# Two attention layers with feed-forward and mixture-of-experts stages over sixteen blocks

A Trainium2 kernel in raw Bass, and a series of changes to it. Each change is traced through the code, then its result is given.

The kernel passes sixteen blocks of 512 tokens through feed-forward, attention and mixture-of-experts stages, with several blocks in flight at once. `timeline()` gives every step a position. `Timeline.close` deals the steps in `SIDE_EVENTS` onto three PSUM side banks and sorts the steps into one instruction order per engine, each shifted by `LAG`. The tensor engine fills banks, the scalar and vector engines empty them, the pool engine does elementwise work in SBUF, and the sync engine issues the DMAs. Semaphores order the engines: `side_full` and `side_read` count fills and reads of each side bank, and named semaphores such as `ffn_done`, `exp_done` and `sm_read` cover the rest.

## The inputs

The reference program's inputs, by name, type and shape:

~~~text
L0_attn_hidden_states: float32 [16, 512, 128]
L0_attn_Wq: float32 [128, 128]
L0_attn_bq: float32 [128]
L0_attn_Wk: float32 [128, 128]
L0_attn_bk: float32 [128]
L0_attn_Wv: float32 [128, 128]
L0_attn_bv: float32 [128]
L0_attn_Wo: float32 [128, 128]
L0_attn_bo: float32 [128]
L0_attn_ln_w: float32 [128]
L0_attn_ln_b: float32 [128]
L0_ffn_W: float32 [128, 128]
L0_ffn_b: float32 [128]
L0_ffn_V_r: float32 [128, 32]
L0_ffn_C: float32 [128, 32]
L1_attn_Wq: float32 [128, 128]
L1_attn_bq: float32 [128]
L1_attn_Wk: float32 [128, 128]
L1_attn_bk: float32 [128]
L1_attn_Wv: float32 [128, 128]
L1_attn_bv: float32 [128]
L1_attn_Wo: float32 [128, 128]
L1_attn_bo: float32 [128]
L1_attn_src_blocks: int32 [3]
L1_attn_tgt_blocks: int32 [3]
L1_ffn_gate_w: float32 [8, 128]
L1_ffn_w1: float32 [8, 128, 128]
L1_ffn_w2: float32 [8, 128, 128]
L1_ffn_w3: float32 [8, 128, 128]
L1_ffn_w1s: float32 [1, 128, 128]
L1_ffn_w2s: float32 [1, 128, 128]
L1_ffn_w3s: float32 [1, 128, 128]
~~~

## The kernel

This version passes the check below. Parts that the changes do not touch are left out, as marked.

~~~python
from contextlib import ExitStack
import numpy as np
import concourse.bass as bass
from concourse import mybir
F32 = mybir.dt.float32
F32R = mybir.dt.float32r
I32 = mybir.dt.int32
U32 = mybir.dt.uint32
ALU = mybir.AluOpType
ACT = mybir.ActivationFunctionType
AX_X = mybir.AxisListType.X
P = 128
NB = 16
S = 512
TC = S // P
NH = 16
HD = P // NH
NG = 4
ROWS = 32
NE = 8
EX = NE + 1
HALF = S // 2
MASK_BLOCK = 64
NJ = S // MASK_BLOCK
TOKENS_OF_BLOCK = MASK_BLOCK // NH
EPS = 1e-5
RSQRT_GUESS = float(0x5F3759DF)
ADD0 = 3 * HD
VW = HD + 1
NX = 5
QUADS = 3
B_ST = 0
B_SM = 2
B_UT = 4
B_SIDE, SIDES = 5, 3
WIN = 8
TURN = 12 * WIN
SM_AT = (0, 1, 2, 3, 5, 6, 8, 9)
JOB = 10
UNIT = 1.75
S1_AT = (0, 8, 24, 40)
S2_AT = (48, 64, 80, 88)
S2_MAX_AT = (31, 42, 63, 73)
L1_AT = (16, 32, 56, 72)
L1_MAX_AT = (0, 10, 21, 52)
SIDE_EVENTS = frozenset("ffn_xt ffn_y p0_xt p0_qkv p0_op turn state rows o_t o_y m_xt m_logits m_gt m_gu m_down "
                        "p1_xt p1_qkv p1_op".split())
HOP = 0.8
LAG = {
    "act": {n: HOP for n in "st ffn_xt p0_xt p1_xt o_t m_xt p0_op p1_op state m_gt m_gu".split()},
    "dve": {**{n: HOP for n in "sm ffn_y p0_qkv p1_qkv turn rows o_y m_logits m_down m_probs".split()},
            "m_gu": 2 * HOP},
    "pool": {**{n: HOP for n in "ffn_stats p0_stats p1_stats m_stats p0_sums p0_hi p1_hi m_index".split()},
             "turn": 2 * HOP},
    "sp": {"m_gt": 2 * HOP, "p1_values": HOP},
    "pe": {},
}
class Timeline:
    def __init__(self):
        self.marks = []
    def at(self, pos, name, *args):
        self.marks.append((pos, len(self.marks), name, args))
    def close(self):
        self.no, self.use, count, numbered = {}, {}, {}, []
        ends, uses, moved = [-1e9] * SIDES, [0] * SIDES, {}
        marks = sorted(self.marks, key=lambda m: m[:2], reverse=True)
        def put_back(mark):
            at = len(marks)
            while at and marks[at - 1][:2] < mark[:2]:
                at -= 1
            marks.insert(at, mark)
        while marks:
            pos, i, name, args = marks.pop()
            key = (name,) + args
            if name in SIDE_EVENTS:
                half = moved.get(key[:-1]) if name == "m_down" and args[-1] else None
                if half is not None:
                    bank, first = half
                    if pos < first + 0.7:
                        put_back((first + 0.7, i, name, args))
                        continue
                else:
                    bank = min(range(SIDES), key=lambda k: ends[k])
                    if pos < ends[bank] + 0.15:
                        put_back((ends[bank] + 0.15, i, name, args))
                        continue
                    self.use[key] = bank, uses[bank]
                    uses[bank] += 1
                    if name == "m_down":
                        moved[key[:-1]] = bank, pos
                ends[bank] = pos + (1e6 if name == "m_down" and half is None else 0) + \
                    max(LAG[e].get(name, 0) for e in ("act", "dve"))
            n = count[name] = count.get(name, -1) + 1
            self.no[key] = n
            numbered.append((pos, i, name, args, n))
        self.order = {e: sorted(numbered, key=lambda m: (m[0] + lag.get(m[2], 0), m[1])) for e, lag in LAG.items()}
        return self
def window(t, start, kind, b, g):
    for i in range(WIN):
        t.at(start + i, "st", kind, b, g, i)
    for kc in range(TC):
        t.at(start + 2 * kc + 3.3, "pv", kind, b, g, kc)
    t.at(start + 10.2, "uts", kind, b, g)
    t.at(start + 11.2, "turn", kind, b, g)
    if kind == "S1":
        t.at(start + 14.2, "state", b, g)
def max_job(t, start, kind, b, g):
    seen = [0, 0]
    for slot in SM_AT:
        half = (start + slot + 1) % 2
        t.at(start + slot + 0.01, "sm", kind, b, g, half, seen[half])
        seen[half] += 1
    t.at(start + JOB + 0.6, "mx", kind, b, g)
    t.at(start + JOB + 1.2, "rows", kind, b, g)
def ffn_events(t, start, b, k):
    t.at(start, "ffn_stats", b, k)
    t.at(start + 1.4, "ffn_xt", b, k)
    t.at(start + 2.4, "ffn_bias", b, k)
    t.at(start + 4.2, "ffn_y", b, k)
def moe_events(t, start, units, b, k):
    t.at(start, "m_stats", b, k)
    t.at(start + 1.4, "m_xt", b, k)
    t.at(start + 3.8, "m_logits", b, k)
    t.at(start + 5.2, "m_probs", b, k)
    t.at(start + 7, "m_index", b, k)
    t.at(start + 9.2, "m_gt", b, k)
    for e in range(EX):
        t.at(units + 2 * UNIT * e - 2, "m_xe", b, k, e)
        for h in range(2):
            t.at(units + UNIT * (2 * e + h) + 0.5, "m_gu", b, k, e, h)
    for tc in range(TC):
        for part in range(2):
            t.at(units + 2 * UNIT * EX + 1.4 + 2 * tc + part, "m_down", b, k, tc, part)
def moe_length():
    return 2 * UNIT * EX + 10
def timeline():
    t = Timeline()
    for b in range(NB):
        t0 = b * TURN
        t.at(t0 - 60, "load", b)
        ffn_events(t, t0 - 37, b, 0)
        p = t0 - 30.5
        t.at(p, "p0_stats", b)
        t.at(p + 1.4, "p0_xt", b)
        t.at(p + 4, "p0_res", b)
        for tc in range(TC):
            t.at(p + 4.6 + tc, "p0_qkv", b, tc)
        t.at(p + 9.4, "p0_squares", b)
        t.at(p + 11.5, "p0_sums", b)
        for i in range(2):
            t.at(p + 17 + i, "p0_hi", b, i)
        for g, at in enumerate((-11, -9, -5, 2)):
            for i in range(2):
                t.at(t0 + at + i + 0.4, "p0_op", b, g, i)
        for g in range(NG):
            window(t, t0 + S1_AT[g], "S1", b, g)
            window(t, t0 + S2_AT[g], "S2", b, g)
            max_job(t, t0 + S2_MAX_AT[g], "S2", b, g)
            window(t, t0 + 2 * TURN + L1_AT[g], "L1", b, g)
            max_job(t, t0 + 2 * TURN + L1_MAX_AT[g], "L1", b, g)
        o = t0 + TURN + 5
        t.at(o + 0.4, "o_t", b, 0)
        t.at(o + 1.9, "o_y", b, 0)
        ffn_events(t, o + 3.2, b, 1)
        moe_events(t, o + 8.5, t0 + TURN + 30, b, 0)
        p = t0 + TURN + 72
        t.at(p, "p1_stats", b)
        t.at(p + 1.4, "p1_xt", b)
        t.at(p + 2.4, "p1_res", b)
        for tc in range(TC):
            t.at(p + 4.2 + tc, "p1_qkv", b, tc)
        t.at(p + 8, "p1_values", b)
        for i in range(2):
            t.at(p + 8.2 + i, "p1_hi", b, i)
            for n in range(TC):
                t.at(p + 11.4 + 4 * i + n, "p1_op", b, n, i)
        o = t0 + 2 * TURN + 85
        t.at(o + 0.4, "o_t", b, 1)
        t.at(o + 1.9, "o_y", b, 1)
        if b < NB - 2:
            units = t0 + 3 * TURN + 72
            moe_events(t, t0 + 3 * TURN + 54, units, b, 1)
        else:
            units = o + (17 if b == NB - 1 else 27)
            moe_events(t, o + 3.2, units, b, 1)
        t.at(units + moe_length(), "store", b)
    return t.close()
def signals(nc, ctx, names):
    return {n: ctx.enter_context(nc.semaphore(n)) for n in names.split()}
def build(nc, x, ffn_wT, ffn_vT, ffn_cT, ffn_b, wqkv0, bqkv0, wo0, bo0, lnw, lnb,
          wqkv1, bqkv1, wo1, bo1, src, tgt, gateT, w13, w2, ident, consts, out):
    line = timeline()
    order, no, use = line.order, line.no, line.use
    with ExitStack() as ctx:
        def sb(name, shape, dt=F32):
            return ctx.enter_context(nc.sbuf_tensor(name, shape, dt))
        ps = ctx.enter_context(nc.psum_tensor("ps", [P, 8, 512], F32))
        gates_dram = [nc.dram_tensor(f"gates_dram{i}", [EX * S], F32).ap() for i in range(2)]
        id_sb = sb("id_sb", [P, P])
        con = sb("con", [P, 25])
        weff = sb("weff", [P, P])
        wqkv = [sb(f"wqkv_{i}", [P, 3 * P]) for i in range(2)]
        bqkv = [sb(f"bqkv_{i}", [P, 3 * P]) for i in range(2)]
        wo = [sb(f"wo_{i}", [P, P]) for i in range(2)]
        bo = [sb(f"bo_{i}", [P, P]) for i in range(2)]
        bffn = sb("bffn", [P, P])
        gate_w = sb("gate_w", [P, NE])
        w13_sb = sb("w13_sb", [P, EX, 2, P])
        w2_sb = sb("w2_sb", [P, EX, P])
        maskb = sb("maskb", [P, NJ])
        X = [sb(f"X{i}", [P, TC, P]) for i in range(NX)]
        xT_a = sb("xT_a", [P, S])
        xT_b = sb("xT_b", [P, S])
        xT_m = [sb(f"xT_m{i}", [P, S]) for i in range(2)]
        O = [sb(f"O{i}", [P, TC, P]) for i in range(2)]
        OT = xT_b
# ... lines 217 to 236 left out
        G = sb("G", [P, EX * S])
        gT = sb("gT", [EX, S])
        xe = [sb(f"xe{i}", [P, S]) for i in range(2)]
        th = [sb(f"th{i}", [P, HALF]) for i in range(2)]
        hid = sb("hid", [P, EX, S])
        lg = sb("lg", [P, TC, NE])
        lmax = sb("lmax", [P, TC])
# ... lines 244 to 248 left out
        pick = [sb(f"pick{i}", [P, TC, NE]) for i in range(2)]
        gate = sb("gate", [P, TC, EX])
        loaded = ctx.enter_context(nc.semaphore("loaded"))
        zeroed = ctx.enter_context(nc.semaphore("zeroed"))
        prep = ctx.enter_context(nc.semaphore("prep"))
        weff_psum = ctx.enter_context(nc.semaphore("weff_psum"))
        folded = ctx.enter_context(nc.semaphore("folded"))
# ... lines 256 to 273 left out
        with nc.Block() as setup:
            @setup.sync
            def _(sp):
                for dst, source in loads:
                    sp.dma_start(dst, source).then_inc(loaded, 16)
                sp.wait_ge(loaded, 16 * len(loads))
            @setup.gpsimd
            def _(pool):
                zero = [stack0[0][:], stack0[1][:], qstack[:], mx[:], v_tok[:],
                        v_sb[0][0][:], v_sb[0][1][:], v_sb[1][0][:], v_sb[1][1][:]]
                for t in zero:
                    nc.gpsimd.memset(t, 0.0).then_inc(zeroed, 1)
                pool.wait_ge(zeroed, len(zero))
                ones = [stack0[0][:, :, ADD0:ADD0 + 1], v_tok[:, :, :, HD:HD + 1]]
                ones += [v[:, 0:TC * NH * VW].rearrange("p (x e) -> p x e", e=VW)[:, :, HD:HD + 1] for v in v_sb[0]]
# ... lines 289 to 291 left out
            def _(pe):
                pe.wait_ge(loaded, 16 * len(loads))
                nc.tensor.matmul(ps[:, 0, 0:P], vT, cT, start=True, stop=True).then_inc(weff_psum, 1)
                pe.wait_ge(prep, 5)
                nc.tensor.matmul(ps[:, 1, 0:P], cmat, weff[:], start=True, stop=True)
# ... lines 297 to 305 left out
            def _(dve):
                n = [0]
                def link(ins):
                    n[0] += 1
                    ins.then_inc(prep, 1)
                    dve.wait_ge(prep, n[0])
                scale = float(HD) ** -0.5
                dve.wait_ge(loaded, 16 * len(loads))
                link(nc.vector.tensor_scalar(cmat, id_sb[:], -1.0 / P, None, ALU.add))
                link(nc.vector.tensor_scalar(scaled, wqkv[0][:], lnw_sb, None, ALU.mult))
# ... lines 316 to 344 left out
        x_loaded = [ctx.enter_context(nc.semaphore(f"x_loaded{i}")) for i in range(2)]
        stored = [ctx.enter_context(nc.semaphore(f"stored{i}")) for i in range(2)]
        side_full = [ctx.enter_context(nc.semaphore(f"side_full{i}")) for i in range(SIDES)]
        side_read = [ctx.enter_context(nc.semaphore(f"side_read{i}")) for i in range(SIDES)]
        gates_in = [ctx.enter_context(nc.semaphore(f"gates_in{i}")) for i in range(3)]
# ... lines 350 to 359 left out
        def side_bank(key):
            return ps[:, B_SIDE + use[key][0], :]
        def filled(key):
            return side_full[use[key][0]], use[key][1] + 1
        def read(key):
            return side_read[use[key][0]], use[key][1] + 1
        def full_signal(key):
            return side_full[use[key][0]]
        def read_signal(key):
            return side_read[use[key][0]]
        def tok(b):
            return X[b % NX]
        def window_no(kind, b, g):
            return no[("uts", kind, b, g)]
        def job_no(kind, b, g):
            return no[("mx", kind, b, g)]
        def run_no(b, k):
            return no[("m_stats", b, k)]
        def layer(kind):
            return 1 if kind == "L1" else 0
        def values_of(kind, b):
            return v_sb[layer(kind)][b % 2]
        def x_ready(b, k):
            if k == 0:
                return x_loaded[b % 2], 16 * (b // 2 + 1)
            return sem["o_added"], no[("o_y", b, 0)] + 1
        def moe_x_ready(b, k):
            if k == 0:
                return sem["ffn_done"], no[("ffn_y", b, 1)] + 1
            return sem["o_added"], no[("o_y", b, 1)] + 1
        gu_of = {no[key]: key for key in use if key[0] == "m_gu"}
        def play(engine, steps):
            for _, _, name, args, n in order[engine]:
                if name in steps:
                    steps[name](n, *args)
        block = ctx.enter_context(nc.Block())
        @block.sync
        def _(sp):
            def load(n, b):
                if b >= NX:
                    sp.wait_ge(stored[(b - NX) % 2], 16 * ((b - NX) // 2 + 1))
                sp.dma_start(tok(b)[:], x_dram[b]).then_inc(x_loaded[b % 2], 16)
            def m_gt(n, b, k):
                sp.wait_ge(*read(("m_gt", b, k)))
                sp.dma_start(gates_dram[n % 2].rearrange("(e s) -> e s", e=EX), gT[:]).then_inc(sem["gates_out"], 16)
                sp.wait_ge(sem["gates_out"], 16 * (n + 1))
                if n:
                    sp.wait_ge(sem["m_xe"], EX * n)
                for c in range(3):
                    cols = slice(c * 3 * S, (c + 1) * 3 * S)
                    sp.dma_start(G[:, cols], gates_dram[n % 2][cols].partition_broadcast(P)).then_inc(gates_in[c], 16)
            def p1_values(n, b):
                sp.wait_ge(*read(("p1_qkv", b, TC - 1)))
                v = v_sb[1][b % 2][:, 0:TC * NH * VW].rearrange("p (k g x) -> p k g x", k=TC, g=NG)
                source = v_tok[:].rearrange("p (k q) c e -> p k q (c e)", q=NG)
                for g in range(NG):
                    for q in range(NG):
                        sp.dma_start(v[ROWS * q:ROWS * (q + 1), :, g, :],
                                     source[ROWS * g:ROWS * (g + 1), :, q, :]).then_inc(sem["v_moved"], 16)
            def store(n, b):
                sp.wait_ge(*read(("m_down", b, 1, TC - 1, 0)))
                sp.dma_start(out_dram[b], tok(b)[:]).then_inc(stored[b % 2], 16)
            play("sp", dict(load=load, m_gt=m_gt, p1_values=p1_values, store=store))
            for i in range(2):
                sp.wait_ge(stored[i], 16 * (NB // 2))
        @block.tensor
        def _(pe):
            def take_side(key):
                if use[key][1]:
                    pe.wait_ge(side_read[use[key][0]], use[key][1])
                return side_bank(key)
            def turn_chunks(key, blocks):
                bank = take_side(key)
                for i, t in enumerate(blocks):
                    ins = nc.tensor.transpose(bank[:, i * P:(i + 1) * P], t, id_sb[:])
                ins.then_inc(full_signal(key), 1)
            def project(key, xT, weight, width):
                bank = take_side(key)
                for tc in range(TC):
                    ins = nc.tensor.matmul(bank[:, tc * width:(tc + 1) * width], xT[:, tc * P:(tc + 1) * P], weight,
                                           start=True, stop=True)
                ins.then_inc(full_signal(key), 1)
            def token_chunks(b):
                return [tok(b)[:, tc, :] for tc in range(TC)]
            def ffn_xt(n, b, k):
                pe.wait_ge(*x_ready(b, k))
                turn_chunks(("ffn_xt", b, k), token_chunks(b))
            def ffn_y(n, b, k):
                pe.wait_ge(*read(("ffn_xt", b, k)))
                project(("ffn_y", b, k), xT_a, weff[:], P)
            def p0_xt(n, b):
                pe.wait_ge(sem["ffn_done"], no[("ffn_y", b, 0)] + 1)
                turn_chunks(("p0_xt", b), token_chunks(b))
            def p1_xt(n, b):
                pe.wait_ge(*read(("m_down", b, 0, TC - 1, 0)))
                turn_chunks(("p1_xt", b), token_chunks(b))
            def qkv(key, xT, a, tc):
                bank = take_side(key)
                nc.tensor.matmul(bank[:, 0:3 * P], xT[:, tc * P:(tc + 1) * P], wqkv[a][:],
                                 start=True, stop=True).then_inc(full_signal(key), 1)
            def p0_qkv(n, b, tc):
                pe.wait_ge(*read(("p0_xt", b)))
                qkv(("p0_qkv", b, tc), xT_a, 0, tc)
            def p1_qkv(n, b, tc):
                pe.wait_ge(*read(("p1_xt", b)))
                qkv(("p1_qkv", b, tc), xT_b, 1, tc)
            def p0_op(n, b, g, i):
                pe.wait_ge(sem["p0_lo"], 2 * b + i + 1)
                turn_chunks(("p0_op", b, g, i),
                            [stack0[i][:, tc * NH + NG * g:tc * NH + NG * (g + 1), :] for tc in range(TC)])
            def p1_op(n, b, c, i):
                pe.wait_ge(sem["p1_lo"], 2 * b + i + 1)
                turn_chunks(("p1_op", b, c, i), [stack1[i][:, TC * h:TC * (h + 1), :] for h in range(NG * c, NG * c + NG)])
            def st(n, kind, b, g, i):
                a = layer(kind)
                if i == 0 and kind == "S1":
                    pe.wait_ge(*read(("p0_op", b, g, 1)))
                elif i == 0:
                    pe.wait_ge(sem["rows_added"], job_no(kind, b, g) + 1)
                if n:
                    pe.wait_ge(sem["exp_done"], n)
                for h in range(2):
                    j, kc = 2 * (i % 2) + h, i // 2
                    rows = slice(ROWS * j, ROWS * (j + 1))
                    nc.tensor.matmul(ps[:, B_ST + h, :],
                                     kT[a][rows, g * S + kc * P:g * S + (kc + 1) * P], qT[a][rows, g * S:(g + 1) * S],
                                     start=True, stop=True).then_inc(sem["st_ready"], 1)
            def pv(n, kind, b, g, kc):
                w = window_no(kind, b, g)
                v = values_of(kind, b)
                if kc == 0:
                    if kind == "S1":
                        pe.wait_ge(*read(("p0_qkv", b, TC - 1)))
                    if kind == "L1":
                        pe.wait_ge(sem["v_moved"], 16 * 16 * (b + 1))
                    if w:
                        pe.wait_ge(sem["ut_copied"], w)
                pe.wait_ge(sem["exp_done"], 2 * (n + 1))
                for j in range(NG):
                    at = (kc * NH + NG * g + j) * VW
                    ins = nc.tensor.matmul(ps[ROWS * j:ROWS * (j + 1), B_UT, :], v[:, at:at + ROWS],
                                           probs[:, n % QUADS, j, :], start=(kc == 0), stop=(kc == TC - 1))
                ins.then_inc(sem["pv_done"], 1)
            def turn(n, kind, b, g):
                pe.wait_ge(sem["ut_copied"], n + 1)
                turn_chunks(("turn", kind, b, g), [uts[:, tc * P:(tc + 1) * P] for tc in range(TC)])
            def state(n, b, g):
                pe.wait_ge(sem["state_lo"], n + 1)
                turn_chunks(("state", b, g), [qstack[:, NG * tc:NG * (tc + 1), :] for tc in range(TC)])
            def sm(n, kind, b, g, half, tc):
                a = layer(kind)
                if n % (2 * TC) == 0 and a == 0:
                    pe.wait_ge(*read(("state", b, g)))
                elif n % (2 * TC) == 0:
                    pe.wait_ge(*read(("p1_op", b, TC - 1, 0)))
                    pe.wait_ge(*read(("p1_op", b, TC - 1, 1)))
                if n:
                    pe.wait_ge(sem["sm_read"], n)
                for h in range(2):
                    j = 2 * half + h
                    rows = slice(ROWS * j, ROWS * (j + 1))
                    nc.tensor.matmul(ps[:, B_SM + h, :], qT[a][rows, g * S + tc * P:g * S + (tc + 1) * P],
                                     kT[a][rows, g * S:(g + 1) * S], start=True, stop=True).then_inc(sem["sm_ready"], 1)
            def rows(n, kind, b, g):
                pe.wait_ge(sem["mx_ready"], n + 1)
                turn_chunks(("rows", kind, b, g), [mx[:, NG * tc:NG * (tc + 1), :] for tc in range(TC)])
            def o_t(n, b, a):
                pe.wait_ge(o_part[a], NG * (b + 1))
                turn_chunks(("o_t", b, a), [O[a][:, tc, :] for tc in range(TC)])
            def o_y(n, b, a):
                pe.wait_ge(*read(("o_t", b, a)))
                project(("o_y", b, a), OT, wo[a][:], P)
            def m_xt(n, b, k):
                pe.wait_ge(*moe_x_ready(b, k))
                turn_chunks(("m_xt", b, k), token_chunks(b))
            def m_logits(n, b, k):
                pe.wait_ge(*read(("m_xt", b, k)))
                project(("m_logits", b, k), xT_m[n % 2], gate_w[:], NE)
            def m_gt(n, b, k):
                pe.wait_ge(sem["m_gated"], n + 1)
                bank = take_side(("m_gt", b, k))
                for tc in range(TC):
                    ins = nc.tensor.transpose(bank[0:EX, tc * P:(tc + 1) * P], gate[:, tc, :], id_sb[:])
                ins.then_inc(full_signal(("m_gt", b, k)), 1)
            def m_gu(n, b, k, e, h):
                run, key = run_no(b, k), ("m_gu", b, k, e, h)
                if h == 0:
                    pe.wait_ge(sem["m_xe"], EX * run + e + 1)
                bank = take_side(key)
                source = xe[(EX * run + e) % 2][:, HALF * h:HALF * (h + 1)]
                for i in range(2):
                    ins = nc.tensor.matmul(bank[:, HALF * i:HALF * (i + 1)], w13_sb[:, e, i, :], source,
                                           start=True, stop=True)
                ins.then_inc(full_signal(key), 1)
            def m_down(n, b, k, tc, part):
                key = ("m_down", b, k, tc, 0)
                if part == 0:
                    pe.wait_ge(*read(("m_gu", b, k, NE, tc // 2)))
                    take_side(key)
                for e in ((0, 1, 2, 3, 4), (5, 6, 7, 8))[part]:
                    ins = nc.tensor.matmul(side_bank(key)[:, 0:P], hid[:, e, tc * P:(tc + 1) * P], w2_sb[:, e, :],
                                           start=(e == 0), stop=(e == EX - 1))
                if part == 1:
                    ins.then_inc(full_signal(key), 1)
            play("pe", dict(ffn_xt=ffn_xt, ffn_y=ffn_y, p0_xt=p0_xt, p0_qkv=p0_qkv, p0_op=p0_op, st=st, pv=pv, turn=turn,
                      state=state, sm=sm, rows=rows, o_t=o_t, o_y=o_y, m_xt=m_xt, m_logits=m_logits, m_gt=m_gt,
                      m_gu=m_gu, m_down=m_down, p1_xt=p1_xt, p1_qkv=p1_qkv, p1_op=p1_op))
        @block.scalar
        def _(act):
            def copy_out(key, dst):
                act.wait_ge(*filled(key))
                nc.scalar.activation(dst, side_bank(key), ACT.Copy).then_inc(read_signal(key), 1)
            def ffn_xt(n, b, k):
                copy_out(("ffn_xt", b, k), xT_a[:])
            def p0_xt(n, b):
                copy_out(("p0_xt", b), xT_a[:])
            def p1_xt(n, b):
                copy_out(("p1_xt", b), xT_b[:])
            def o_t(n, b, a):
                copy_out(("o_t", b, a), OT[:])
            def m_xt(n, b, k):
                if n >= 2:
                    act.wait_ge(sem["m_xe"], EX * (n - 1))
                copy_out(("m_xt", b, k), xT_m[n % 2][:])
            def p0_op(n, b, g, i):
                copy_out(("p0_op", b, g, i), (kT, qT)[i][0][:, g * S:(g + 1) * S])
            def p1_op(n, b, c, i):
                key = ("p1_op", b, c, i)
                dst = (kT, qT)[i][1][:].rearrange("p (g c t) -> p c g t", g=NG, c=NH)[:, NG * c:NG * (c + 1), :, :]
                act.wait_ge(*filled(key))
                nc.scalar.activation(dst, side_bank(key).rearrange("p (c g t) -> p c g t", c=NG, g=NG),
                                     ACT.Copy).then_inc(read_signal(key), 1)
            def st(n, kind, b, g, i):
                quad = n // 2
                if n % 2 == 0 and quad >= QUADS:
                    act.wait_ge(sem["pv_done"], quad - QUADS + 1)
                j = 2 * (n % 2)
                act.wait_ge(sem["st_ready"], 2 * (n + 1))
                nc.scalar.activation(probs[:, quad % QUADS, j:j + 2, :], ps[:, B_ST:B_ST + 2, :],
                                     ACT.Exp).then_inc(sem["exp_done"], 1)
            def uts_copy(n, kind, b, g):
                act.wait_ge(sem["pv_done"], TC * (n + 1))
                dst, source = uts[:], ps[:, B_UT, :]
                if kind == "L1":
                    dst = dst.rearrange("p (t c) -> p c t", c=NH)
                    source = source.rearrange("p (c t) -> p c t", c=NH)
                nc.scalar.activation(dst, source, ACT.Copy).then_inc(sem["ut_copied"], 1)
            def state(n, b, g):
                copy_out(("state", b, g), qT[0][:, g * S:(g + 1) * S])
            def m_probs(n, b, k):
                act.wait_ge(sem["m_shifted"], n + 1)
                nc.scalar.activation(el[:], el[:], ACT.Exp).then_inc(sem["m_exped"], 1)
            def m_gt(n, b, k):
                key = ("m_gt", b, k)
                act.wait_ge(*filled(key))
                if n:
                    act.wait_ge(sem["gates_out"], 16 * n)
                nc.scalar.activation(gT[:], side_bank(key)[0:EX, :], ACT.Copy).then_inc(read_signal(key), 1)
            def m_gu(n, b, k, e, h):
                key = ("m_gu", b, k, e, h)
                act.wait_ge(*filled(key))
                if n >= 2:
                    act.wait_ge(*read(gu_of[n - 2]))
                nc.scalar.activation(th[n % 2][:], side_bank(key)[:, 0:HALF], ACT.Tanh,
                                     scale=0.5).then_inc(sem["m_tanh"], 1)
            play("act", dict(ffn_xt=ffn_xt, p0_xt=p0_xt, p1_xt=p1_xt, o_t=o_t, m_xt=m_xt, p0_op=p0_op, p1_op=p1_op, st=st,
                      uts=uts_copy, state=state, m_probs=m_probs, m_gt=m_gt, m_gu=m_gu))
        @block.vector
        def _(dve):
            steps = [0]
            def link(ins):
                steps[0] += 1
                ins.then_inc(sem["dve_step"], 1)
                dve.wait_ge(sem["dve_step"], steps[0])
            def guess(y, v):
                return nc.vector.tensor_scalar(y.bitcast(I32), v.bitcast(I32), -0.5, RSQRT_GUESS, ALU.mult, ALU.add)
            def moments(b, mv):
                for tc in range(TC):
                    ins = nc.vector.bn_stats(stats[:, tc, :], tok(b)[:, tc, :])
                link(ins)
                for tc in range(TC):
                    ins = nc.vector.bn_aggr(mv[:, tc, :], stats[:, tc, :])
                link(ins)
            def norm_input(b, mv, nt, signal):
                moments(b, mv)
                link(nc.vector.tensor_scalar(nt[:, 0, :], mv[:, :, 1], EPS, None, ALU.add))
                guess(nt[:, 1, :], nt[:, 0, :]).then_inc(signal, 1)
            def ffn_stats(n, b, k):
                dve.wait_ge(*x_ready(b, k))
                norm_input(b, f_mv, f_n, sem["ffn_var"])
            def ffn_y(n, b, k):
                key = ("ffn_y", b, k)
                dve.wait_ge(sem["ffn_r"], n + 1)
# ... lines 653 to 663 left out
            def p0_stats(n, b):
                dve.wait_ge(sem["ffn_done"], no[("ffn_y", b, 0)] + 1)
                moments(b, p0_mv)
                nc.vector.tensor_scalar(p0_n[:, 0, 0:TC], p0_mv[:, :, 1], EPS, None, ALU.add)
                link(nc.vector.tensor_scalar(p0_n[:, 0, TC:2 * TC], p0_mv[:, :, 1], 1.0 + EPS, EPS * EPS,
                                             ALU.mult, ALU.add))
                guess(p0_n[:, 1, :], p0_n[:, 0, :]).then_inc(sem["p0_var"], 1)
            def qkv(key, a, tc, r, v_dst):
# ... lines 672 to 675 left out
                nc.vector.scalar_tensor_tensor(out=v_dst, in0=bank[:, 2 * P:3 * P].rearrange("p (h d) -> p h d", d=HD),
                                               scalar=r, in1=bqkv[a][:, 2 * P:3 * P].rearrange("p (h d) -> p h d", d=HD),
                                               op0=ALU.mult, op1=ALU.add).then_inc(read_signal(key), 1)
            def p0_qkv(n, b, tc):
                if tc == 0:
                    dve.wait_ge(sem["p0_r"], b + 1)
                v = v_sb[0][b % 2][:, 0:TC * NH * VW].rearrange("p (k h e) -> p k h e", k=TC, h=NH)
                qkv(("p0_qkv", b, tc), 0, tc, p0_n[:, 1, TC + tc:TC + tc + 1], v[:, tc, :, 0:HD])
            def p0_sums(n, b):
                dve.wait_ge(sem["p0_squared"], b + 1)
                link(nc.vector.tensor_reduce(norm[:, 0, :].rearrange("p (x w) -> p x w", w=2),
                                             stack0[0][:, :, 0:2 * HD].rearrange("p x (w d) -> p x w d", d=HD),
                                             AX_X, ALU.add))
                link(nc.vector.tensor_scalar(norm[:, 0, :], norm[:, 0, :], 1e-24, None, ALU.max))
                guess(norm[:, 1, :], norm[:, 0, :]).then_inc(sem["p0_summed"], 1)
            def heads0(i):
                return stack0[i][:].rearrange("p (c h) e -> p c h e", c=TC)
            def heads1(i):
                return stack1[i][:].rearrange("p (h c) e -> p c h e", c=TC)
            def source_of(a, i):
                off = P if i == 0 else 0
                return qk[a][:, :, off:off + P].rearrange("p c (h d) -> p c h d", d=HD)
            def p0_hi(n, b, i):
                dve.wait_ge(sem["p0_unit"], b + 1)
                nc.vector.tensor_copy(heads0(i)[:, :, :, 0:HD].bitcast(F32R), source_of(0, i)).then_inc(sem["p0_hi"], 1)
            def p1_stats(n, b):
                dve.wait_ge(*read(("m_down", b, 0, TC - 1, 0)))
                norm_input(b, p1_mv, p1_n, sem["p1_var"])
            def p1_qkv(n, b, tc):
                if tc == 0:
                    dve.wait_ge(sem["p1_r"], b + 1)
                    if b:
                        dve.wait_ge(sem["v_moved"], 16 * 16 * b)
                qkv(("p1_qkv", b, tc), 1, tc, p1_n[:, 1, tc:tc + 1], v_tok[:, :, tc, 0:HD])
            def p1_hi(n, b, i):
                if i == 0:
                    dve.wait_ge(*read(("p1_qkv", b, TC - 1)))
                nc.vector.tensor_copy(heads1(i)[:, :, :, 0:HD].bitcast(F32R), source_of(1, i)).then_inc(sem["p1_hi"], 1)
            def turn(n, kind, b, g):
                key = ("turn", kind, b, g)
                bank = side_bank(key).rearrange("p (x e) -> p x e", e=ROWS)
# ... lines 717 to 719 left out
                if kind == "S1":
                    nc.vector.tensor_tensor(st8[:], bank[:, :, 0:HD], inv, ALU.mult).then_inc(read_signal(key), 1)
                    dve.wait_ge(*read(key))
                    nc.vector.tensor_copy(qstack[:, :, 0:HD].bitcast(F32R), st8[:]).then_inc(sem["state_hi"], 1)
# ... lines 724 to 732 left out
            def sm(n, kind, b, g, half, tc):
                dve.wait_ge(sem["sm_ready"], 2 * (n + 1))
                nc.vector.tensor_reduce(negmax[job_no(kind, b, g) % 2][:, tc, 2 * half:2 * half + 2],
                                        ps[:, B_SM:B_SM + 2, :], AX_X, ALU.max, negate=True).then_inc(sem["sm_read"], 1)
            def mx_fill(n, kind, b, g):
                dve.wait_ge(sem["sm_read"], 2 * TC * (n + 1))
                nc.vector.tensor_copy(mx[:, :, ADD0:ROWS],
                                      negmax[n % 2][:].rearrange("p c j -> p (c j)").unsqueeze(2)
                                      .to_broadcast([P, TC * NG, ROWS - ADD0])).then_inc(sem["mx_ready"], 1)
            def rows(n, kind, b, g):
                key = ("rows", kind, b, g)
                target = qT[layer(kind)][:, g * S:(g + 1) * S]
                dve.wait_ge(*filled(key))
                nc.vector.tensor_tensor(target, side_bank(key), target.bitcast(F32), ALU.add).then_inc(read_signal(key), 1)
                dve.wait_ge(*read(key))
                dve.sem_inc(sem["rows_added"], 1)
# ... lines 749 to 756 left out
            def m_stats(n, b, k):
                dve.wait_ge(*moe_x_ready(b, k))
                norm_input(b, m_mv, m_n, sem["m_var"])
# ... lines 760 to 770 left out
            def m_probs(n, b, k):
                dve.wait_ge(sem["m_exped"], n + 1)
                link(nc.vector.tensor_reduce(lmax[:], el[:], AX_X, ALU.add))
                link(nc.vector.reciprocal(lmax[:], lmax[:]))
                link(nc.vector.tensor_tensor(pr[:], el[:], lmax[:].unsqueeze(2).to_broadcast([P, TC, NE]), ALU.mult))
            def m_index(n, b, k):
# ... lines 777 to 787 left out
                ins.then_inc(sem["m_indexed"], 1)
            def m_gu(n, b, k, e, h):
                key = ("m_gu", b, k, e, h)
                dve.wait_ge(sem["m_tanh"], n + 1)
                link(nc.vector.scalar_tensor_tensor(out=th[n % 2][:], in0=th[n % 2][:], scalar=1.0,
                                                    in1=side_bank(key)[:, 0:HALF], op0=ALU.add, op1=ALU.mult))
                nc.vector.tensor_tensor(hid[:, e, HALF * h:HALF * (h + 1)], side_bank(key)[:, HALF:S], th[n % 2][:],
                                        ALU.mult).then_inc(read_signal(key), 1)
            def m_down(n, b, k, tc, part):
                if part == 0:
                    return
# ... lines 799 to 806 left out
        def _(pool):
            steps = [0]
            def link(ins):
                steps[0] += 1
                ins.then_inc(sem["pool_step"], 1)
                pool.wait_ge(sem["pool_step"], steps[0])
# ... lines 813 to 822 left out
            def wide(tile):
                return tile[:].unsqueeze(1).to_broadcast([P, TC, P])
            def per_token(tile):
                return tile.unsqueeze(2).to_broadcast([P, TC, P])
            def ffn_stats(n, b, k):
                pool.wait_ge(sem["ffn_var"], n + 1)
                newton(f_n).then_inc(sem["ffn_r"], 1)
            def ffn_bias(n, b, k):
                pool.wait_ge(*filled(("ffn_xt", b, k)))
                nc.gpsimd.tensor_tensor(tok(b)[:], tok(b)[:], wide(bffn), ALU.add).then_inc(sem["ffn_biased"], 1)
            def p0_stats(n, b):
                pool.wait_ge(sem["p0_var"], b + 1)
                newton(p0_n).then_inc(sem["p0_r"], 1)
            def p0_res(n, b):
                pool.wait_ge(sem["p0_r"], b + 1)
                pool.wait_ge(*filled(("p0_xt", b)))
                nc.gpsimd.tensor_tensor(p0_m[:, 0, :], p0_mv[:, :, 0], p0_n[:, 1, 0:TC], ALU.mult)
                link(nc.gpsimd.tensor_scalar(p0_m[:, 1, :], p0_n[:, 1, 0:TC], 1.0, None, ALU.add))
# ... lines 841 to 843 left out
            def qk_heads(a, i):
                off = P if i == 0 else 0
                return qk[a][:, :, off:off + P].rearrange("p c (h d) -> p c h d", d=HD)
            def heads0(i):
                return stack0[i][:].rearrange("p (c h) e -> p c h e", c=TC)
            def heads1(i):
                return stack1[i][:].rearrange("p (h c) e -> p c h e", c=TC)
            def p0_squares(n, b):
                pool.wait_ge(*read(("p0_qkv", b, TC - 1)))
                for i in range(2):
                    ins = nc.gpsimd.tensor_tensor(heads0(0)[:, :, :, HD * i:HD * (i + 1)], qk_heads(0, i), qk_heads(0, i),
                                                  ALU.mult)
                ins.then_inc(sem["p0_squared"], 1)
# ... lines 857 to 864 left out
            def low_parts(stacked, source, i, signal):
                lo, dup = (HD, 2 * HD) if i == 0 else (2 * HD, HD)
                nc.gpsimd.tensor_tensor(stacked[:, :, :, lo:lo + HD].bitcast(F32R), source, stacked[:, :, :, 0:HD],
                                        ALU.subtract)
                nc.gpsimd.tensor_copy(stacked[:, :, :, dup:dup + HD], stacked[:, :, :, 0:HD]).then_inc(signal, 1)
            def p0_hi(n, b, i):
                pool.wait_ge(sem["p0_hi"], n + 1)
                low_parts(heads0(i), qk_heads(0, i), i, sem["p0_lo"])
            def p1_stats(n, b):
                pool.wait_ge(sem["p1_var"], b + 1)
                newton(p1_n).then_inc(sem["p1_r"], 1)
            def p1_res(n, b):
                pool.wait_ge(*filled(("p1_xt", b)))
                nc.gpsimd.tensor_tensor(tok(b)[:], tok(b)[:], wide(bo[1]), ALU.add).then_inc(sem["p1_res"], 1)
            def p1_hi(n, b, i):
                pool.wait_ge(sem["p1_hi"], n + 1)
                low_parts(heads1(i), qk_heads(1, i), i, sem["p1_lo"])
            def turn(n, kind, b, g):
                if kind == "S1":
                    m = no[("state", b, g)]
# ... lines 885 to 888 left out
            def m_stats(n, b, k):
                pool.wait_ge(sem["m_var"], n + 1)
                newton(m_n).then_inc(sem["m_r"], 1)
            def m_index(n, b, k):
# ... lines 893 to 897 left out
                nc.gpsimd.tensor_tensor(gate[:, :, 0:NE], pick[0][:], r.to_broadcast([P, TC, NE]),
                                        ALU.mult).then_inc(sem["m_gated"], 1)
            def m_xe(n, b, k, e):
                run = run_no(b, k)
                if e == 0:
# ... lines 903 to 907 left out
                nc.gpsimd.tensor_tensor(xe[n % 2][:], xT_m[run % 2][:], G[:, e * S:(e + 1) * S],
                                        ALU.mult).then_inc(sem["m_xe"], 1)
            play("pool", dict(ffn_stats=ffn_stats, ffn_bias=ffn_bias, p0_stats=p0_stats, p0_res=p0_res, p0_squares=p0_squares,
                      p0_sums=p0_sums, p0_hi=p0_hi, p1_stats=p1_stats, p1_res=p1_res, p1_hi=p1_hi, turn=turn,
                      m_stats=m_stats, m_index=m_index, m_xe=m_xe))
def kernel(**inputs):
# ... lines 914 to 916 left out
    def cat(*ws):
        return np.ascontiguousarray(np.concatenate(ws, axis=-1))
# ... lines 919 to 925 left out
    consts = np.concatenate([static, own[:, None] == blocks, np.tile(blocks, (P, 1)), own[:, None]], 1)
# ... lines 927 to 942 left out
    args = {k: nc.dram_tensor(f"in_{k}", v.shape, mybir.dt.from_np(v.dtype), kind="ExternalInput").ap()
            for k, v in arrays.items()}
    shape = arrays["x"].shape
    args["out"] = nc.dram_tensor("out_0", shape, F32, kind="ExternalOutput").ap()
# ... lines 947 to 950 left out
~~~

## The check

Each version is built for the chip and then run in the instruction-level simulator with its race detector on. The run must end, and the outputs must be finite and agree with the reference within bounds. A version can fail by a data race (a PSUM bank conflict among them), a semaphore race, a deadlock, NaN or inf, wrong values, a read of memory that it has not written, or a refusal by the build. The simulator fills memory that was never written with NaN and refuses most reads of bytes that still belong to an earlier tile.

## Change 1, to the kernel above

~~~diff
--- before.py
+++ after.py
@@ -43,8 +43,16 @@
 S2_MAX_AT = (31, 42, 63, 73)
 L1_AT = (16, 32, 56, 72)
 L1_MAX_AT = (0, 10, 21, 52)
+LAST = (NB - 1) * TURN
+L1_END = {NB - 2: tuple(LAST + TURN + i for i in (10, 20, 30, 40)), NB - 1: tuple(LAST + TURN + i for i in (90, 100, 110, 120))}
+L1_MAX_END = 14
+UNIT_END = 1.1
+OUT1_END = {NB - 2: LAST + TURN + 52, NB - 1: LAST + TURN + 132}
+MOE0_END = LAST + TURN + 24
+P1_END = LAST + TURN + 55
+MOE1_END = {NB - 3: LAST + TURN + 54, NB - 2: LAST + TURN + 84, NB - 1: LAST + TURN + 149}
 SIDE_EVENTS = frozenset("ffn_xt ffn_y p0_xt p0_qkv p0_op turn state rows o_t o_y m_xt m_logits m_gt m_gu m_down "
-                        "p1_xt p1_qkv p1_op".split())
+                        "p1_xt p1_qkv p1_op warm".split())
 HOP = 0.8
 LAG = {
     "act": {n: HOP for n in "st ffn_xt p0_xt p1_xt o_t m_xt p0_op p1_op state m_gt m_gu".split()},
@@ -85,6 +93,10 @@
                         put_back((ends[bank] + 0.15, i, name, args))
                         continue
                     self.use[key] = bank, uses[bank]
+                    if name == "warm":
+                        ends[bank] = pos + 0.3
+                        numbered.append((pos, i, name, args, count.setdefault(name, 0)))
+                        continue
                     uses[bank] += 1
                     if name == "m_down":
                         moved[key[:-1]] = bank, pos
@@ -98,6 +110,8 @@
 def window(t, start, kind, b, g):
     for i in range(WIN):
         t.at(start + i, "st", kind, b, g, i)
+        if b == 0 and kind != "L1" or b == 1 and kind == "S1" or b == NB - 1 and kind == "L1":
+            t.at(start + i + 0.5, "warm", kind, b, g, i)
     for kc in range(TC):
         t.at(start + 2 * kc + 3.3, "pv", kind, b, g, kc)
     t.at(start + 10.2, "uts", kind, b, g)
@@ -117,7 +131,7 @@
     t.at(start + 1.4, "ffn_xt", b, k)
     t.at(start + 2.4, "ffn_bias", b, k)
     t.at(start + 4.2, "ffn_y", b, k)
-def moe_events(t, start, units, b, k):
+def moe_events(t, start, units, unit, b, k):
     t.at(start, "m_stats", b, k)
     t.at(start + 1.4, "m_xt", b, k)
     t.at(start + 3.8, "m_logits", b, k)
@@ -125,14 +139,13 @@
     t.at(start + 7, "m_index", b, k)
     t.at(start + 9.2, "m_gt", b, k)
     for e in range(EX):
-        t.at(units + 2 * UNIT * e - 2, "m_xe", b, k, e)
+        t.at(units + 2 * unit * e - 2, "m_xe", b, k, e)
         for h in range(2):
-            t.at(units + UNIT * (2 * e + h) + 0.5, "m_gu", b, k, e, h)
+            t.at(units + unit * (2 * e + h) + 0.5, "m_gu", b, k, e, h)
     for tc in range(TC):
         for part in range(2):
-            t.at(units + 2 * UNIT * EX + 1.4 + 2 * tc + part, "m_down", b, k, tc, part)
-def moe_length():
-    return 2 * UNIT * EX + 10
+            t.at(units + 2 * unit * EX + 1.4 + 2 * tc + part, "m_down", b, k, tc, part)
+    return units + 2 * unit * EX + 10
 def timeline():
     t = Timeline()
     for b in range(NB):
@@ -156,14 +169,19 @@
             window(t, t0 + S1_AT[g], "S1", b, g)
             window(t, t0 + S2_AT[g], "S2", b, g)
             max_job(t, t0 + S2_MAX_AT[g], "S2", b, g)
-            window(t, t0 + 2 * TURN + L1_AT[g], "L1", b, g)
-            max_job(t, t0 + 2 * TURN + L1_MAX_AT[g], "L1", b, g)
+            at = L1_END[b][g] if b in L1_END else t0 + 2 * TURN + L1_AT[g]
+            window(t, at, "L1", b, g)
+            max_job(t, at - L1_MAX_END if b in L1_END else t0 + 2 * TURN + L1_MAX_AT[g], "L1", b, g)
         o = t0 + TURN + 5
         t.at(o + 0.4, "o_t", b, 0)
         t.at(o + 1.9, "o_y", b, 0)
         ffn_events(t, o + 3.2, b, 1)
-        moe_events(t, o + 8.5, t0 + TURN + 30, b, 0)
         p = t0 + TURN + 72
+        if b < NB - 1:
+            moe_events(t, o + 8.5, t0 + TURN + 30, UNIT, b, 0)
+        else:
+            moe_events(t, o + 8.5, MOE0_END, UNIT_END, b, 0)
+            p = P1_END
         t.at(p, "p1_stats", b)
         t.at(p + 1.4, "p1_xt", b)
         t.at(p + 2.4, "p1_res", b)
@@ -174,16 +192,15 @@
             t.at(p + 8.2 + i, "p1_hi", b, i)
             for n in range(TC):
                 t.at(p + 11.4 + 4 * i + n, "p1_op", b, n, i)
-        o = t0 + 2 * TURN + 85
+        o = OUT1_END.get(b, t0 + 2 * TURN + 85)
         t.at(o + 0.4, "o_t", b, 1)
         t.at(o + 1.9, "o_y", b, 1)
-        if b < NB - 2:
-            units = t0 + 3 * TURN + 72
-            moe_events(t, t0 + 3 * TURN + 54, units, b, 1)
+        if b < NB - 3:
+            end = moe_events(t, t0 + 3 * TURN + 54, t0 + 3 * TURN + 72, UNIT, b, 1)
         else:
-            units = o + (17 if b == NB - 1 else 27)
-            moe_events(t, o + 3.2, units, b, 1)
-        t.at(units + moe_length(), "store", b)
+            units = MOE1_END[b]
+            end = moe_events(t, max(o + 3.2, units - 16), units, UNIT_END, b, 1)
+        t.at(end, "store", b)
     return t.close()
 def signals(nc, ctx, names):
     return {n: ctx.enter_context(nc.semaphore(n)) for n in names.split()}
@@ -428,6 +445,9 @@
                 if use[key][1]:
                     pe.wait_ge(side_read[use[key][0]], use[key][1])
                 return side_bank(key)
+            def warm(n, kind, b, g, i):
+                nc.tensor.matmul(take_side(("warm", kind, b, g, i))[:, 0:HALF], id_sb[:], w13_sb[:, 0, :, :],
+                                 start=True, stop=True)
             def turn_chunks(key, blocks):
                 bank = take_side(key)
                 for i, t in enumerate(blocks):
@@ -561,7 +581,7 @@
                                            start=(e == 0), stop=(e == EX - 1))
                 if part == 1:
                     ins.then_inc(full_signal(key), 1)
-            play("pe", dict(ffn_xt=ffn_xt, ffn_y=ffn_y, p0_xt=p0_xt, p0_qkv=p0_qkv, p0_op=p0_op, st=st, pv=pv, turn=turn,
+            play("pe", dict(warm=warm, ffn_xt=ffn_xt, ffn_y=ffn_y, p0_xt=p0_xt, p0_qkv=p0_qkv, p0_op=p0_op, st=st, pv=pv, turn=turn,
                       state=state, sm=sm, rows=rows, o_t=o_t, o_y=o_y, m_xt=m_xt, m_logits=m_logits, m_gt=m_gt,
                       m_gu=m_gu, m_down=m_down, p1_xt=p1_xt, p1_qkv=p1_qkv, p1_op=p1_op))
         @block.scalar
~~~

The change adds signal-free `warm` matmuls into side banks during selected windows and gives the last blocks an earlier, tighter schedule of L1 windows, layer-1 projection and MoE runs. Two things are to be checked: whether each `warm` write falls only on a bank whose last contents were read, with `side_full` and `side_read` counts unchanged, and whether every `m_down` read of `hid` precedes the next run's `m_gu` writes.

In `close`, a `warm` mark takes the bank with the smallest `ends`, stores `self.use[key] = bank, uses[bank]` and reaches `continue` before `uses[bank] += 1`. `take_side` then waits until `side_read` has counted every earlier real use of that bank, so the write follows the last read. The next real use has the same number, and the tensor engine plays it later; matmuls complete in program order (the Trainium skill, "TensorE: Matmul & The Clock Gate"), so it overwrites its columns before signalling. An `m_down` bank between its two parts has `ends` raised by `1e6`, so no `warm` enters it. Without a `then_inc`, both counts stay.

In positions after `LAST`, the last `m_down` and the next run's first `m_gu` stand at 111.9 and 120.5, 148.2 and 150.5, 178.2 and 180.5, 208.2 and 245.5. The vector write of `hid` needs `m_tanh`, hence the new `m_gu` matmul, which the tensor engine completes after the older `m_down` matmuls. Their reads of `hid` are over by then. Block 14's last `p1_op`, at 90.4, and block 15's, at 169.4, also precede the first `sm` that waits for them, at 92.01 and 172.01.

Verdict: it passes the check.

Result: the version passed the check.

## Change 2, to the kernel above

~~~diff
--- before.py
+++ after.py
@@ -1,3 +1,4 @@
+import heapq
 from contextlib import ExitStack
 import numpy as np
 import concourse.bass as bass
@@ -59,30 +60,24 @@
     def __init__(self):
         self.marks = []
     def at(self, pos, name, *args):
-        self.marks.append((pos, len(self.marks), name, args))
+        heapq.heappush(self.marks, (pos, len(self.marks), name, args))
     def close(self):
         self.no, self.use, count, numbered = {}, {}, {}, []
         ends, uses, moved = [-1e9] * SIDES, [0] * SIDES, {}
-        marks = sorted(self.marks, key=lambda m: m[:2], reverse=True)
-        def put_back(mark):
-            at = len(marks)
-            while at and marks[at - 1][:2] < mark[:2]:
-                at -= 1
-            marks.insert(at, mark)
-        while marks:
-            pos, i, name, args = marks.pop()
+        while self.marks:
+            pos, i, name, args = heapq.heappop(self.marks)
             key = (name,) + args
             if name in SIDE_EVENTS:
                 half = moved.get(key[:-1]) if name == "m_down" and args[-1] else None
                 if half is not None:
                     bank, first = half
                     if pos < first + 0.7:
-                        put_back((first + 0.7, i, name, args))
+                        heapq.heappush(self.marks, (first + 0.7, i, name, args))
                         continue
                 else:
                     bank = min(range(SIDES), key=lambda k: ends[k])
                     if pos < ends[bank] + 0.15:
-                        put_back((ends[bank] + 0.15, i, name, args))
+                        heapq.heappush(self.marks, (ends[bank] + 0.15, i, name, args))
                         continue
                     self.use[key] = bank, uses[bank]
                     uses[bank] += 1
@@ -139,7 +134,7 @@
         t0 = b * TURN
         t.at(t0 - 60, "load", b)
         ffn_events(t, t0 - 37, b, 0)
-        p = t0 - 30.5
+        p = t0 - 31.5
         t.at(p, "p0_stats", b)
         t.at(p + 1.4, "p0_xt", b)
         t.at(p + 4, "p0_res", b)
@@ -149,7 +144,7 @@
         t.at(p + 11.5, "p0_sums", b)
         for i in range(2):
             t.at(p + 17 + i, "p0_hi", b, i)
-        for g, at in enumerate((-11, -9, -5, 2)):
+        for g, at in enumerate((-12, -10, -5, 2)):
             for i in range(2):
                 t.at(t0 + at + i + 0.4, "p0_op", b, g, i)
         for g in range(NG):
~~~

The change keeps `self.marks` as a heap, filled by `heappush` in `at` and drained by `heappop` in `close`, and moves the `p0` events and first `p0_op` groups one unit earlier. Two things are to be checked: whether `close` takes marks, including those pushed back, in the order of position and index, and whether `ffn_y` still precedes `p0_stats`, which waits on `ffn_done`, in the vector order.

Each mark is a tuple of position, unique index, name and arguments. `at` fills the list with `heappush`, and a mark pushed back keeps its index. `heappop` therefore yields the order that sorting on `m[:2]` gave, and the first place holds.

Block 4's `ffn_y` is at 384 - 37 + 4.2 = 351.2. Block 2's `m_down` took one bank at 350.9. Block 0's `m_gt` and block 1's `rows`, also at 351.2 but with lower indices, take the other two until 352.0. So `ffn_y` is pushed to 352.15, and with `HOP` its vector position is 352.95. `p0_stats` of block 4, without lag, is now at 352.5.

It waits for `ffn_done` to reach `no[("ffn_y", b, 0)] + 1`, which is 8, with seven `ffn_y` steps ahead. The tensor handler signals only its bank, and the scalar, pool and sync engines play no `ffn_y`, so the eighth increment is the vector's own, queued behind this wait. The tensor engine then stops at the `sm` of 353.01, whose predecessor's read is behind it too. Nothing can proceed.

Verdict: it deadlocks.

Result: the version deadlocked.

~~~text
DeadlockException: Deadlock detected!
simulate(): machine quiescent with 66 timeline(s) still parked — deadlock:
  core 0 I-23302: parked on SemWait { wait: SyncWait { sync_type: semaphore, id: 122, ant_name: Some("pv_done"), wait_mode: sem_ge_imm, wait_value: Some(144), wait_reg: None }, receive_overhead_ns: 8 }
  core 0 I-23304: parked on DeviceAcquire { device: Engine { engine: Activation, component: WAIT_STAGE }, role: OTHER, parts: DeviceParts { mask: 65535, mode: 0 } }
  core 0 I-23306: parked on DeviceAcquire { device: Engine { engine: Activation, component: WAIT_STAGE }, role: OTHER, parts: DeviceParts { mask: 65535, mode: 0 } }
  core 0 I-261: parked on SemWait { wait: SyncWait { sync_type: semaphore, id: 113, ant_name: Some("side_read1"), wait_mode: sem_ge_imm, wait_value: Some(89), wait_reg: None }, receive_overhead_ns: 0 }
[cut]
~~~

## Change 3, on top of change 1

~~~diff
--- before.py
+++ after.py
@@ -44,13 +44,13 @@
 L1_AT = (16, 32, 56, 72)
 L1_MAX_AT = (0, 10, 21, 52)
 LAST = (NB - 1) * TURN
-L1_END = {NB - 2: tuple(LAST + TURN + i for i in (10, 20, 30, 40)), NB - 1: tuple(LAST + TURN + i for i in (90, 100, 110, 120))}
+L1_END = {NB - 2: tuple(LAST + TURN + i for i in (6, 16, 26, 36)), NB - 1: tuple(LAST + TURN + i for i in (86, 96, 106, 116))}
 L1_MAX_END = 14
 UNIT_END = 1.1
-OUT1_END = {NB - 2: LAST + TURN + 52, NB - 1: LAST + TURN + 132}
+OUT1_END = {NB - 2: LAST + TURN + 48, NB - 1: LAST + TURN + 128}
 MOE0_END = LAST + TURN + 24
 P1_END = LAST + TURN + 55
-MOE1_END = {NB - 3: LAST + TURN + 54, NB - 2: LAST + TURN + 84, NB - 1: LAST + TURN + 149}
+MOE1_END = {NB - 3: LAST + TURN + 47, NB - 2: LAST + TURN + 76, NB - 1: LAST + TURN + 144}
 SIDE_EVENTS = frozenset("ffn_xt ffn_y p0_xt p0_qkv p0_op turn state rows o_t o_y m_xt m_logits m_gt m_gu m_down "
                         "p1_xt p1_qkv p1_op warm".split())
 HOP = 0.8
~~~

The change moves the last two blocks' L1 windows and output projections four units earlier, and the last three layer-1 MoE runs five to eight units earlier. Two things are to be checked: whether all `p1_op` transposes of a block precede, in tensor-engine order, the first `sm` that waits for their reads, and whether `m_down` finishes reading `hid` before the next run's `m_gu` overwrites it.

Positions here count from `LAST`. Block 14's `p` is 72, so its `p1_op` marks are at 83.4 to 86.4 for `i` 0 and 87.4 to 90.4 for `i` 1. Its first `max_job` starts at 96 + 6 - 14 = 88, which puts the first `sm` at 88.01. After 64 `S2` and 56 `L1` jobs, that `sm` has `n` 960, a multiple of `2 * TC`, so it waits for the reads of `("p1_op", b, TC - 1, 0)` and `("p1_op", b, TC - 1, 1)`.

The second read is the scalar copy, which waits for `side_full`, raised by transposes placed at 90.4, behind the waiting `sm` on the tensor engine. The circle closes there. Block 12's `m_gu` at 88.25 is also behind, so the scalar engine starves, and the vector engine waits for `sm_ready`.

A second fault lies in `hid`. Block 13's `m_gu` for expert 0, half 1, placed at 144.6, rewrites columns 256 to 511, while block 15's `m_down` reads columns 384 to 511 from 147.2. The tensor engine stops long before it.

Verdict: it deadlocks.

Result: the version deadlocked.

~~~text
DeadlockException: Deadlock detected!
simulate(): machine quiescent with 27 timeline(s) still parked — deadlock:
  core 0 I-20902: parked on SemWait { wait: SyncWait { sync_type: semaphore, id: 114, ant_name: Some("side_read2"), wait_mode: sem_ge_imm, wait_value: Some(562), wait_reg: None }, receive_overhead_ns: 12 }
  core 0 I-28941: parked on SemWait { wait: SyncWait { sync_type: semaphore, id: 111, ant_name: Some("side_full2"), wait_mode: sem_ge_imm, wait_value: Some(561), wait_reg: None }, receive_overhead_ns: 4 }
  core 0 I-38481: parked on SemWait { wait: SyncWait { sync_type: semaphore, id: 124, ant_name: Some("sm_ready"), wait_mode: sem_ge_imm, wait_value: Some(1922), wait_reg: None }, receive_overhead_ns: 7 }
[cut]
~~~

## Change 4, to the kernel above

~~~diff
--- before.py
+++ after.py
@@ -1,3 +1,4 @@
+import heapq
 from contextlib import ExitStack
 import numpy as np
 import concourse.bass as bass
@@ -63,26 +64,20 @@
     def close(self):
         self.no, self.use, count, numbered = {}, {}, {}, []
         ends, uses, moved = [-1e9] * SIDES, [0] * SIDES, {}
-        marks = sorted(self.marks, key=lambda m: m[:2], reverse=True)
-        def put_back(mark):
-            at = len(marks)
-            while at and marks[at - 1][:2] < mark[:2]:
-                at -= 1
-            marks.insert(at, mark)
-        while marks:
-            pos, i, name, args = marks.pop()
+        while self.marks:
+            pos, i, name, args = heapq.heappop(self.marks)
             key = (name,) + args
             if name in SIDE_EVENTS:
                 half = moved.get(key[:-1]) if name == "m_down" and args[-1] else None
                 if half is not None:
                     bank, first = half
                     if pos < first + 0.7:
-                        put_back((first + 0.7, i, name, args))
+                        heapq.heappush(self.marks, (first + 0.7, i, name, args))
                         continue
                 else:
                     bank = min(range(SIDES), key=lambda k: ends[k])
                     if pos < ends[bank] + 0.15:
-                        put_back((ends[bank] + 0.15, i, name, args))
+                        heapq.heappush(self.marks, (ends[bank] + 0.15, i, name, args))
                         continue
                     self.use[key] = bank, uses[bank]
                     uses[bank] += 1
@@ -139,7 +134,7 @@
         t0 = b * TURN
         t.at(t0 - 60, "load", b)
         ffn_events(t, t0 - 37, b, 0)
-        p = t0 - 30.5
+        p = t0 - 31.5
         t.at(p, "p0_stats", b)
         t.at(p + 1.4, "p0_xt", b)
         t.at(p + 4, "p0_res", b)
@@ -149,7 +144,7 @@
         t.at(p + 11.5, "p0_sums", b)
         for i in range(2):
             t.at(p + 17 + i, "p0_hi", b, i)
-        for g, at in enumerate((-11, -9, -5, 2)):
+        for g, at in enumerate((-12, -10, -5, 2)):
             for i in range(2):
                 t.at(t0 + at + i + 0.4, "p0_op", b, g, i)
         for g in range(NG):
~~~

The change drains `self.marks` in `close` with `heappop` and `heappush`, leaves `at` unchanged, and moves the `p0` events and first two `p0_op` groups one unit earlier. Two things are to be checked: whether `ffn_y` still precedes `p0_stats`, which waits on `ffn_done`, in the vector order, and whether the list that `at` fills satisfies the heap order `heappop` needs to return marks by position.

`p0_stats` of block 1 is no side mark and keeps position 64.5. Block 1's `ffn_y` sits at list place 389, under place 194, an `st` at 253. It leaves late and is pushed far past 64.5, so the vector order is wrong here. That wait, however, comes long after the vector's first one, at -37.

`at` only appends. Block 0's first `m_gt`, at 118.7, has place 287, below place 71, a `pv` at 211.3; `heappop` moves this mark up behind the marks above it, so it leaves after them. The `p1_op` marks at 179.4 to 186.4 lie under marks up to 201.01, leave first and raise all three `ends` past 179. The `m_gt` is pushed beyond that.

On the sync engine, its wait stood at 120.3, before `load` of block 2 at 132. Now loads 0, 1 and 2 run with no wait between. Loads 0 and 2 both raise `x_loaded[0]` by 16 in single engine steps (the Trainium skill, "DMA: Bandwidth & Descriptors"), so the first `ffn_stats` may pass its wait for 16 before block 0 has landed.

Verdict: it fails with a semaphore race.

Result: the version failed with a semaphore race.

~~~text
SemaphoreRace: DVE (I-29191) waits for semaphore $105 x_loaded0 >= 16, which can be met by SP (I-194) (incremented it to 16) and also by SP (I-196) (incremented it to 32): on hardware the wait may pass after either.
~~~

## Change 5, on top of change 1

~~~diff
--- before.py
+++ after.py
@@ -152,7 +152,7 @@
         t0 = b * TURN
         t.at(t0 - 60, "load", b)
         ffn_events(t, t0 - 37, b, 0)
-        p = t0 - 30.5
+        p = t0 - 31.5
         t.at(p, "p0_stats", b)
         t.at(p + 1.4, "p0_xt", b)
         t.at(p + 4, "p0_res", b)
@@ -162,7 +162,7 @@
         t.at(p + 11.5, "p0_sums", b)
         for i in range(2):
             t.at(p + 17 + i, "p0_hi", b, i)
-        for g, at in enumerate((-11, -9, -5, 2)):
+        for g, at in enumerate((-12, -10, -5, 2)):
             for i in range(2):
                 t.at(t0 + at + i + 0.4, "p0_op", b, g, i)
         for g in range(NG):
~~~

The change moves the `p0` events of every block, and its `p0_op` events for groups 0 and 1, one unit earlier. Two things are to be checked: whether the previous block's reads of `qT[0]` and `kT[0]` for those groups end before the `p0_op` copies overwrite them, and whether `ffn_y`, after any side-bank delay, stays ahead of `p0_stats` and its `ffn_done` wait in the vector order.

Measured from the previous block's start, the `p0_op` marks are now at 84.4 and 85.4 for group 0 and at 86.4 and 87.4 for group 1. That block's last `st` reads of these groups are at 55 and 71, its `sm` reads end at 40.01 and 51.01, and its `rows` additions precede those `st` by `rows_added`. The scalar copy waits for transposes that the tensor engine completes after those matmuls. This place holds.

Block 4's `ffn_y` asks for a bank at 384 - 32.8 = 351.2, where no `warm` mark lies. One bank is held by block 2's `m_down` from 350.9. Block 0's `m_gt` and block 1's `rows`, at the same 351.2 and recorded earlier, hold the others until 352.0. `ffn_y` moves to 352.15, and to 352.95 on the vector engine, while `p0_stats` stands at 352.5.

`p0_stats` needs `ffn_done` at 8, with seven `ffn_y` steps ahead of it. No other engine's `ffn_y` step raises `ffn_done`, so the eighth increment comes from the vector's own `ffn_y`, behind the wait. The vector engine blocks itself, and its readers' absence stops the rest.

Verdict: it deadlocks.

Result: the version deadlocked.

~~~text
DeadlockException: Deadlock detected!
simulate(): machine quiescent with 66 timeline(s) still parked — deadlock:
  core 0 I-23558: parked on SemWait { wait: SyncWait { sync_type: semaphore, id: 122, ant_name: Some("pv_done"), wait_mode: sem_ge_imm, wait_value: Some(144), wait_reg: None }, receive_overhead_ns: 8 }
  core 0 I-23560: parked on DeviceAcquire { device: Engine { engine: Activation, component: WAIT_STAGE }, role: OTHER, parts: DeviceParts { mask: 65535, mode: 0 } }
  core 0 I-23562: parked on DeviceAcquire { device: Engine { engine: Activation, component: WAIT_STAGE }, role: OTHER, parts: DeviceParts { mask: 65535, mode: 0 } }
  core 0 I-261: parked on SemWait { wait: SyncWait { sync_type: semaphore, id: 113, ant_name: Some("side_read1"), wait_mode: sem_ge_imm, wait_value: Some(92), wait_reg: None }, receive_overhead_ns: 0 }
[cut]
~~~
